# A change to a kernel

A Trainium2 kernel in raw Bass. Each change is traced through the code before it is run; then its result is given, and at the end why.

## The inputs

From the reference program:

~~~python
kernel_name = 'mk_adaln_attn_ffn_d2_seqx_r8_8de148'
~~~

The reference program's inputs, by name, type and shape:

~~~text
x: float32 [16, 128, 128]
cond_1024: float32 [16, 128]
L0_attn_key: float32 [256, 2, 128]
L0_attn_value: float32 [256, 2, 128]
L0_attn_in_proj_weight: float32 [384, 128]
L0_attn_out_weight: float32 [128, 128]
L0_cond2_weight_matrix: float32 [256, 128]
L0_cond2_W_proj: float32 [128, 128]
L0_cond2_b_proj: float32 [128]
L0_ffn_W_fc: float32 [512, 128]
L0_ffn_b_fc: float32 [512]
L0_ffn_A_fc: float32 [16, 128]
L0_ffn_B_fc: float32 [512, 16]
L0_ffn_W_proj: float32 [128, 512]
L0_ffn_b_proj: float32 [128]
L0_ffn_A_proj: float32 [16, 512]
L0_ffn_B_proj: float32 [128, 16]
L1_cond_Wx: float32 [128, 128]
L1_cond_Wh: float32 [128, 128]
L1_cond_b: float32 [128]
L1_attn_w_a: float32 [128, 128]
L1_attn_w_x: float32 [128, 128]
L1_attn_w_out: float32 [128, 64]
L1_attn_mat_v_real: float32 [64, 64]
L1_attn_mat_v_imag: float32 [64, 64]
L1_attn_last_hidden_real: float32 [64]
L1_attn_last_hidden_imag: float32 [64]
L1_cond2_Wxz: float32 [128, 128]
L1_cond2_bxz: float32 [128]
L1_cond2_Whz: float32 [128, 128]
L1_cond2_bhz: float32 [128]
L1_cond2_Wxr: float32 [128, 128]
L1_cond2_bxr: float32 [128]
L1_cond2_Whr: float32 [128, 128]
L1_cond2_bhr: float32 [128]
L1_cond2_Wxh: float32 [128, 128]
L1_cond2_bxh: float32 [128]
L1_cond2_Whh: float32 [128, 128]
L1_cond2_bhh: float32 [128]
L1_cond2_Whq: float32 [128, 128]
L1_cond2_bhq: float32 [128]
L1_ffn_Win: float32 [128, 64]
L1_ffn_bin_: float32 [64]
L1_ffn_W1: float32 [64, 16]
L1_ffn_b1: float32 [64, 16]
L1_ffn_W2: float32 [64, 16]
L1_ffn_b2: float32 [64]
L1_ffn_Wout: float32 [64, 128]
L1_ffn_bout: float32 [128]
~~~

## The kernel

This version passes the check below. Parts that the changes do not touch are left out, as marked.

~~~python
from contextlib import ExitStack
import numpy as np
import concourse.bass as bass
import concourse.mybir as mybir
F32 = mybir.dt.float32
F16 = mybir.dt.float16
BF16 = mybir.dt.bfloat16
I32 = mybir.dt.int32
ACT = mybir.ActivationFunctionType
ALU = mybir.AluOpType
AX = mybir.AxisListType
B, T, D = 16, 128, 128
TOK = B * T
NH, HD = 16, 8
F = 512
FB = F // 128
R = 16
NI = 64
NK = 8
CT = 8
CH = CT * B
NCH = T // CT
TILE = 512
NT = TOK // TILE
HB = B // 2
NEWTON_PER_CHUNK = 2
NEWTON_PER_TILE = (4, 3, 3, 0)
RSQRT_MAGIC = float(0x5f3759df)
RSQRT_STEPS = 3
QMAX = 127.0
ROUND = 12582912.0
def bc(ap, axis, n):
    v = ap.unsqueeze(axis)
    return v.to_broadcast(list(v.shape[:axis]) + [n] + list(v.shape[axis + 1:]))
def build(nc, d, out):
    with ExitStack() as ctx:
        def sb(name, shape, dt=F32):
            return ctx.enter_context(nc.sbuf_tensor(name, shape, dt))
        def sem(name):
            return ctx.enter_context(nc.semaphore(name))
        psum = ctx.enter_context(nc.psum_tensor("psum", [128, 8, 512], F32))
        bank = [psum[:, i, :] for i in range(8)]
        x_all = sb("x_all", [128, TOK])
        cond = sb("cond", [128, B])
        w_qkv = sb("w_qkv", [128, 3, 128])
        w_o = sb("w_o", [128, 128])
        ident = sb("ident", [128, 128])
        ones = sb("ones", [128, 128])
        kmask = sb("kmask", [128, 8])
        vmask = sb("vmask", [128, 8])
        rep_f = sb("rep_f", [128, CT, 128])
        rep = sb("rep", [128, CT, 128], BF16)
        c2_w = sb("c2_w", [128, 3, 128])
        c2_b = sb("c2_b", [128, 1])
        w_ff = sb("w_ff", [128, 2, F])
        a_ff = sb("a_ff", [R, 128 + F])
        b_ff = sb("b_ff", [R, F + 128])
        bias_ff = sb("bias_ff", [128, FB + 1])
# ... lines 59 to 81 left out
        smax = sb("smax", [128, NT, TILE // B])
        ssum = sb("ssum", [128, NT, TILE // B])
        srec = sb("srec", [128, NT, TILE // B])
        qin = sb("qin", [128, 2, CH])
        q_par = sb("q_par", [128, 2, 2, CH])
        kbd = sb("kbd", [128, 2, CT, 8, 16])
        v_s = sb("v_s", [128, 2, 3, 128], BF16)
        v_r1 = sb("v_r1", [128, 128])
        v_r2 = sb("v_r2", [128, 128])
        vbd = sb("vbd", [128, 2, CT * 2, 8, 8])
        pmax = sb("pmax", [128, NH])
        pshift = sb("pshift", [128, NH, 16])
        probs = sb("probs", [128, NH, 16])
        psumr = sb("psumr", [128, NH])
        prec = sb("prec", [128, NH])
# ... lines 97 to 161 left out
        relu = sb("relu", [128, NK, 2 * CH])
        w2_d = sb("w2_d", [128, NK, 64])
        g_s = sb("g_s", [128, 2 * CH])
        ld_w, ld_u, ld_att, ld_ff, ld_v, ld_rec, ld_l1 = (
            sem(n) for n in ("ld_w", "ld_u", "ld_att", "ld_ff", "ld_v", "ld_rec", "ld_l1"))
        ld_x = [sem("ld_x" + str(t)) for t in range(NT)]
        zeros_set, rep_set, q_setup, h0_set, s_div = (sem(n) for n in ("zeros_set", "rep_set", "q_setup", "h0_set", "s_div"))
        (c_prod, c_sum, c_max, c_sub, c_exp, c_tot, c_rec, c_wts) = (
            sem(n) for n in ("c_prod", "c_sum", "c_max", "c_sub", "c_exp", "c_tot", "c_rec", "c_wts"))
        (w_abs, w_max, w_row, w_top, w_diag, w_spread, w_scale, w_quot, w_err, w_lora, w_effs) = (sem(n) for n in (
            "w_abs", "w_max", "w_row", "w_top", "w_diag", "w_spread", "w_scale", "w_quot", "w_err", "w_lora", "w_effs"))
        (u_1, u_g, u_2, u_w, n_sq, n_fro, n_neg, n_sum, n_rec, n_x0) = (sem(n) for n in (
            "u_1", "u_g", "u_2", "u_w", "n_sq", "n_fro", "n_neg", "n_sum", "n_rec", "n_x0"))
        (s_qin, s_qk, s_v, s_qpar, s_kbd, s_v1, s_v2, s_vs, s_vrep, s_vbd, s_sc, s_pmax, s_psub, s_exp, s_psum, s_prec,
         s_pt, s_ptb, s_pv, s_att, s_attt, s_attc, s_o, s_res) = (sem(n) for n in (
             "s_qin", "s_qk", "s_v", "s_qpar", "s_kbd", "s_v1", "s_v2", "s_vs", "s_vrep", "s_vbd", "s_sc", "s_pmax",
             "s_psub", "s_exp", "s_psum", "s_prec", "s_pt", "s_ptb", "s_pv", "s_att", "s_attt", "s_attc", "s_o",
             "s_res"))
        (n_t, n_d, n_x, n_ev) = (sem(n) for n in ("n_t", "n_d", "n_x", "n_ev"))
        (f_lg, f_lgc, f_fc, f_ge, f_pr, f_x) = (sem(n) for n in ("f_lg", "f_lgc", "f_fc", "f_ge", "f_pr", "f_x"))
        (split_w, split_b, split_c, r_mm, r_h16, r_h, r_low) = (
            sem(n) for n in ("split_w", "split_b", "split_c", "r_mm", "r_h16", "r_h", "r_low"))
# ... lines 184 to 194 left out
        def _(sp):
            def load_x(t):
                at = slice(TILE * t, TILE * t + TILE)
                sp.dma_start(x_all[:, at], d["x"][:, at]).then_inc(ld_x[t], 16)
            load_x(0)
            load_x(1)
            for dst, src in ((w_qkv[:, :, :], "w_qkv"), (kmask[:, :], "kmask"), (vmask[:, :], "vmask")):
                sp.dma_start(dst, d[src]).then_inc(ld_att, 16)
            for dst, src in ((ident[:, :], "ident"), (w_ff[:, :, :], "w_ff")):
                sp.dma_start(dst, d[src]).then_inc(ld_w, 16)
            for dst, src in ((rep_f[:, :, :], "rep"), (w_o[:, :], "w_o")):
                sp.dma_start(dst, d[src]).then_inc(ld_att, 16)
            load_x(2)
            load_x(3)
            for dst, src in ((a_ff[:, :], "a_ff"), (b_ff[:, :], "b_ff"), (bias_ff[:, :], "bias_ff")):
                sp.dma_start(dst, d[src]).then_inc(ld_ff, 16)
            sp.dma_start(w_rec[:, :, :], d["w_rec"]).then_inc(ld_rec, 16)
            for dst, src in ((w_rnn[:, :], "w_rnn"), (w_ax[:, :, :], "w_ax"),
                             (w_out2[:, :], "w_out2"), (v_ri[:, :, :], "v_ri"), (h0_ri[:, :], "h0_ri"),
                             (w_gx[:, :, :], "w_gx"), (b_gx[:, :, :], "b_gx"), (b_rnn[:, :], "b_rnn"), (w_q[:, :], "w_q"),
                             (b_q[:, :], "b_q"), (w_in[:, :], "w_in"), (b_in[:, :], "b_in"), (w1[:, :], "w1"),
                             (b1[:, :], "b1"), (w2[:, :], "w2"), (b2[:, :], "b2"), (w_y[:, :], "w_y"),
                             (b_y[:, :], "b_y")):
                sp.dma_start(dst, d[src]).then_inc(ld_l1, 16)
            with sp.Fori(0, NCH // 2) as p:
                sp.wait_ge(q_x, 2 * p + 2)
                sp.dma_start(out[:, bass.ds(p * 2 * CH, 2 * CH)],
                             x_all[:, bass.ds(p * 2 * CH, 2 * CH)]).then_inc(stored, 16)
            sp.wait_ge(stored, 16 * (NCH // 2))
        W_LOADS, U_LOADS, ATT_LOADS, FF_LOADS, V_LOADS, L1_LOADS = 16 * 2, 16 * 3, 16 * 5, 16 * 3, 16 * 2, 16 * 18
        @block.gpsimd
        def _(pool):
            pool.memset(ones[:, :], 1.0).then_inc(zeros_set, 1)
            pool.memset(q_par[:, :, :, :], 0.0).then_inc(zeros_set, 1)
            pool.memset(pt_par[:, :, :, :], 0.0).then_inc(zeros_set, 1)
            pool.memset(vinv_r[:, :], 0.0).then_inc(zeros_set, 1)
            pool.memset(vinv_i[:, :], 0.0).then_inc(zeros_set, 1)
            pool.memset(s_end[:, :, :], 0.0).then_inc(zeros_set, 1)
            pool.memset(s_all[:, :, :, :], 0.0).then_inc(zeros_set, 1)
            pool.memset(keep[:, :, :], 0.0).then_inc(zeros_set, 1)
            pool.wait_ge(ld_att, ATT_LOADS)
            pool.tensor_copy(rep[:, :, :], rep_f[:, :, :]).then_inc(rep_set, 1)
            pool.wait_ge(ld_rec, 16)
            pool.tensor_copy(w_hi[:, :, :], w_rec[:, :, :]).then_inc(split_w, 1)
            pool.wait_ge(split_w, 1)
            pool.tensor_tensor(w_lo[:, :, :], w_rec[:, :, :], w_hi[:, :, :], ALU.subtract).then_inc(split_w, 1)
            pool.wait_ge(ld_w, W_LOADS)
            pool.wait_ge(ld_l1, L1_LOADS)
            pool.wait_ge(split_w, 2)
            for i, half in enumerate((slice(0, 64), slice(64, 128))):
                if i:
                    pool.wait_ge(w2_set, 1)
                pool.tensor_tensor(w2_d[half, :, :], bc(ident[half, half], 1, NK), bc(w2[half, :], 2, 64),
                                   ALU.mult).then_inc(w2_set, 1)
            pool.wait_ge(w2_set, 2)
            pool.memset(ones_b[:, :], 1.0).then_inc(split_b, 1)
            pool.tensor_copy(b_s[:, 0, :, :], b_gx[:, :, :]).then_inc(split_b, 1)
            pool.wait_ge(split_b, 2)
            pool.tensor_tensor(b_r1[:, :, :], b_gx[:, :, :], b_s[:, 0, :, :], ALU.subtract).then_inc(split_b, 1)
            pool.wait_ge(split_b, 3)
            pool.tensor_copy(b_s[:, 1, :, :], b_r1[:, :, :]).then_inc(split_b, 1)
            pool.wait_ge(split_b, 4)
            pool.tensor_tensor(b_s[:, 2, :, :], b_r1[:, :, :], b_s[:, 1, :, :], ALU.subtract).then_inc(split_b, 1)
        ZEROS = 8
        NEWTONS = NEWTON_PER_CHUNK * NCH + sum(NEWTON_PER_TILE)
        def newtons_before(t):
            return NEWTON_PER_CHUNK * NCH + sum(NEWTON_PER_TILE[:t])
        def fc_psum(t, k):
            return bank[2 + k] if t == 0 else bank[2 + k % 2]
        def proj_psum(t):
            return bank[6] if t < NT - 1 else bank[7]
        FFN_AT = ({1: (2, 3), 2: (4, 5), 3: (6, 7)}, {5: (0,), 6: (1,)})
        RELU_AT = ({0: (6,), 1: (7,)}, {4: (0,), 5: (1, 2), 6: (3, 4), 7: (5,)})
        def gate(w, par):
            return bank[2 * par + w % 2][:, CH * (w // 2):CH * (w // 2) + CH]
        @block.tensor
        def _(pe):
            pe.wait_ge(zeros_set, 1)
            def cond_sum(t):
                pe.wait_ge(c_prod, t + 1)
                pe.matmul(bank[t][:, :], ones[:, :], prod[:, t, :], start=True, stop=True).then_inc(c_sum, 1)
            pe.wait_ge(ld_u, U_LOADS)
            pe.matmul(bank[5][:, 0:B], c2_w[:, 0, :], cond[:, :], start=True, stop=True).then_inc(u_1, 1)
            cond_sum(0)
# ... lines 279 to 283 left out
            def low_rank():
                pe.wait_ge(ld_ff, FF_LOADS)
                pe.wait_ge(s_psub, NCH)
                pe.matmul(bank[2][:, :], a_ff[:, 0:128], b_ff[:, 0:F], start=True, stop=True).then_inc(w_lora, 1)
                for k in range(FB):
                    mm = pe.matmul(bank[3][:, 128 * k:128 * k + 128], a_ff[:, 128 + 128 * k:256 + 128 * k],
                                   b_ff[:, F:F + 128], start=True, stop=True)
                mm.then_inc(w_lora, 1)
            def newton_t(n):
                if isinstance(n, int) and n == 0:
                    pe.wait_ge(n_x0, 1)
                else:
                    pe.wait_ge(n_ev, n)
                pe.matmul(bank[7][:, 0:128], a_t[:, :], xx[:, 0, :], start=True, stop=True).then_inc(n_t, 1)
            def newton_x(n):
                pe.wait_ge(n_d, n + 1)
                pe.matmul(bank[7][:, 128:256], xx[:, 1, :], dd[:, :], start=True, stop=True)
                pe.matmul(bank[7][:, 256:384], dd[:, :], xx[:, 1, :], start=True, stop=True).then_inc(n_x, 1)
            def qk(c, par):
                pe.wait_ge(s_qin, c + 1)
                if not (isinstance(c, int) and c == 0):
                    pe.wait_ge(s_kbd, c)
                pe.matmul(bank[4][:, 0:128], w_qkv[:, 0, :], qin[:, par, :], start=True, stop=True)
                pe.matmul(bank[4][:, 128:256], w_qkv[:, 1, :], qin[:, par, :], start=True, stop=True).then_inc(s_qk, 1)
            def v_(c, par):
                if isinstance(c, int) and c == 0:
                    pe.wait_ge(u_w, 1)
                elif not (isinstance(c, int) and c == 1):
                    pe.wait_ge(s_ptb, 2 * c - 2)
                pe.matmul(bank[5][:, 256:384], qin[:, par, :], w_qkv[:, 2, :],
                          start=True, stop=True).then_inc(s_v, 1)
            def ff_logits(t):
                pe.wait_ge(s_res, NCH // NT * (t + 1))
                if t == 0:
                    pe.wait_ge(s_vbd, 2 * NCH)
                if t >= 1:
                    pe.wait_ge(f_lgc, t)
                pe.matmul(bank[0][:, :], c2_w[:, 2, :], x_all[:, TILE * t:TILE * t + TILE],
                          start=True, stop=True).then_inc(f_lg, 1)
            def attn_o(b):
                pe.wait_ge(s_attc, b + 1)
                pe.matmul(bank[6][:, 256:384], w_o[:, :], attn_t[:, :], start=True, stop=True).then_inc(s_o, 1)
            def attention(c, par, front, back, ahead, ahead2):
                n, odd, b = NEWTON_PER_CHUNK * c, 1 - par, c - 1
                if front:
                    pe.wait_ge(s_kbd, c + 1)
                    if back:
                        pe.wait_ge(s_vs, c + 1)
                if back:
                    pe.wait_ge(s_exp, c)
                    for h in range(2):
                        mm = pe.transpose(bank[5][:, 128 * h:128 * h + 128], probs[:, 8 * h:8 * h + 8, :], ident[:, :])
                    mm.then_inc(s_pt, 1)
                if front:
                    for g in range(4):
                        for h in range(2):
                            for o in range(2):
                                mm = pe.matmul(psum[32 * g:32 * g + 32, 2 + h, 0:128],
                                               q_par[64 * h:64 * h + 64, par, o, 32 * g:32 * g + 32],
                                               kbd[64 * h:64 * h + 64, par, 2 * g + o, :, :],
                                               start=(o == 0), stop=(o == 1))
                    mm.then_inc(s_sc, 1)
                if not (isinstance(c, int) and c < 2):
                    attn_o(c - 2)
                if back:
                    newton_x(n - 1)
                if ahead:
                    qk(c + 1, odd)
                if not front:
                    low_rank()
                if front:
                    pe.wait_ge(s_vs, c + 1)
                    if back:
                        pe.wait_ge(s_vbd, 2 * c)
                    for pos in range(CT):
                        for part in range(3):
                            mm = pe.matmul(bank[pos // 4][:, 128 * (pos % 4):128 * (pos % 4) + 128],
                                           rep[:, pos, :], v_s[:, par, part, :],
                                           start=(part == 0), stop=(part == 2))
                        if pos % 4 == 3:
                            mm.then_inc(s_vrep, 1)
                        if pos == 3:
                            newton_t(n)
                if ahead:
                    v_(c + 1, odd)
                if back:
                    pe.wait_ge(s_ptb, 2 * c)
                    pe.wait_ge(s_vbd, 2 * c)
                if front:
                    newton_x(n)
                if not front:
                    pe.wait_ge(s_res, c - 1)
                if back:
                    for g in range(4):
                        for h in range(2):
                            for o in range(2):
                                mm = pe.matmul(bank[6][32 * g:32 * g + 32, 64 * h:64 * h + 64],
                                               pt_par[:, o, h, 32 * g:32 * g + 32],
                                               vbd[:, odd, 2 * (2 * g + o) + h, :, :],
                                               start=(o == 0), stop=(o == 1))
                    mm.then_inc(s_pv, 1)
                if not front:
                    ff_logits(0)
                if front:
                    newton_t(n + 1)
                if back:
                    pe.wait_ge(s_att, c)
                    pe.transpose(bank[6][:, 128:256], attn[:, :, :], ident[:, :]).then_inc(s_attt, 1)
                if not front:
                    attn_o(c - 1)
            pe.wait_ge(ld_att, ATT_LOADS)
            qk(0, 0)
            v_(0, 0)
            pe.wait_ge(ld_w, W_LOADS)
            pe.wait_ge(w_max, 1)
            pe.matmul(bank[6][0:2, 0:128], wmax[:, :], ident[:, :], start=True, stop=True).then_inc(w_row, 1)
            cond_sum(2)
            pe.wait_ge(w_diag, 1)
            pe.matmul(bank[6][:, 128:130], ones[0:2, :], wdiag[:, :], start=True, stop=True).then_inc(w_spread, 1)
            cond_sum(3)
            pe.wait_ge(zeros_set, ZEROS)
            pe.wait_ge(rep_set, 1)
            pe.wait_ge(c_sub, NT)
            run_attention(pe, attention)
            def ff_fc(t, k):
                pe.wait_ge(f_lgc, t + 1)
                if t >= 1:
                    pe.wait_ge(f_ge, FB * t + k - 1)
                pe.matmul(fc_psum(t, k)[:, :], w_eff[:, 0, 128 * k:128 * k + 128], logits[:, t % 2, :],
                          start=True, stop=True).then_inc(f_fc, 1)
            def ff_proj(t, k):
# ... lines 415 to 419 left out
                if k == FB - 1:
                    mm.then_inc(f_pr, 1)
            def ff_step(t, j):
                n, newtons = newtons_before(t), NEWTON_PER_TILE[t] > 0
# ... lines 424 to 454 left out
            def out_weights():
                pe.wait_ge(n_ev, NEWTONS)
                for k in range(2):
                    mm = pe.matmul(bank[7][:, 128 * k:128 * k + 128], v_ri[:, k, :], w_out2[0:64, :],
                                   start=True, stop=True)
                mm.then_inc(o_mm, 1)
# ... lines 461 to 465 left out
            def bias(ps, w, first):
                for part in range(3):
                    pe.matmul(ps, b_s[:, part, w, :], ones_b[:, :], start=(first and part == 0), stop=False,
                              skip_group_check=True)
            def rnn_in(k, par):
                pe.matmul(bank[5][:, CH * par:CH * par + CH], w_rnn[:, :], x_all[:, bass.ds(k * CH, CH)],
                          start=True, stop=False, skip_group_check=True)
            def gate_x(w, par, c):
                pe.matmul(gate(w, par), w_gx[:, w, :], x_all[:, bass.ds(c * CH, CH)], start=False,
                          stop=False, skip_group_check=True)
# ... lines 476 to 482 left out
            def nothing():
                pass
# ... lines 485 to 491 left out
            def scan_y(parts):
                for w in parts:
                    mm = pe.matmul(bank[6][:, 0:CH], g_out[:, w, :], s_all[:, w, :, :], start=(w == 0), stop=(w == 2))
                if 2 in parts:
                    mm.then_inc(y_mm, 1)
# ... lines 497 to 590 left out
        def _(act):
            for dst, src in ((cond[:, :], "cond"), (c2_w[:, :, :], "c2_w"), (c2_b[:, :], "c2_b")):
                act.dma_start(dst, d[src]).then_inc(ld_u, 16)
            for dst, src in ((a_t[:, :], "a_t"), (a_n[:, :], "a_n")):
                act.dma_start(dst, d[src]).then_inc(ld_v, 16)
            act.wait_ge(ld_u, U_LOADS)
            act.wait_ge(u_1, 1)
            act.activation(u_c2[:, :], bank[5][:, 0:B], ACT.Gelu, bias=c2_b[:, 0:1]).then_inc(u_g, 1)
            def cond_exp(t):
                act.wait_ge(c_sub, t + 1)
                act.activation(wts[:, TILE * t:TILE * t + TILE], prod[:, t, :], ACT.Exp,
                               scale=float(D) ** -0.5).then_inc(c_exp, 1)
            def newton_ev(n):
                act.wait_ge(n_x, n + 1)
                act.activation(xx[:, :, :], bank[7][:, 128:384], ACT.Copy).then_inc(n_ev, 1)
            def q_parts(c, par):
                act.wait_ge(s_qk, c + 1)
                for o in range(2):
                    src = bank[4][:, 0:CH].rearrange("p (g o s) -> p g o s", g=4, o=2)[:, :, o, :]
                    dst = q_par[:, par, o, :].rearrange("p (g o s) -> p g o s", g=4, o=2)[:, :, o, :]
                    act.activation(dst, src, ACT.Copy).then_inc(s_qpar, 1)
            def k_heads(c, par, heads):
                for h in heads:
                    op = act.activation(kbd[:, par, :, h, :], bank[4][:, 128:256].rearrange("p (o s) -> p o s", o=CT),
                                        ACT.Copy, scale=kmask[:, h:h + 1])
                    if h == 7:
                        op.then_inc(s_kbd, 1)
            def attention(c, par, front, back, ahead, ahead2):
                n, odd = NEWTON_PER_CHUNK * c, 1 - par
                if back:
                    act.wait_ge(s_pt, c)
                    for o in range(2):
                        src = bank[5][:, 0:256].rearrange("p (h g o s) -> p h g o s", h=2, g=4, o=2)[:, :, :, o, :]
                        dst = pt_par[:, o, :, :].rearrange("p h (g o s) -> p h g o s", g=4, o=2)[:, :, :, o, :]
                        act.activation(dst, src, ACT.Copy).then_inc(s_ptb, 1)
                    newton_ev(n - 1)
                if front:
                    act.wait_ge(s_psub, c + 1)
                    if back:
                        act.wait_ge(s_psum, c)
                    act.activation(probs[:, :, :], pshift[:, :, :], ACT.Exp, scale=HD ** -0.5).then_inc(s_exp, 1)
                if ahead:
                    q_parts(c + 1, odd)
                    k_heads(c + 1, odd, range(4))
                if front:
                    newton_ev(n)
                if ahead:
                    k_heads(c + 1, odd, range(4, 8))
                if back:
                    act.wait_ge(s_attt, c)
                    act.activation(attn_t[:, :], bank[6][:, 128:256], ACT.Copy).then_inc(s_attc, 1)
            cond_exp(0)
            cond_exp(1)
            act.wait_ge(ld_w, W_LOADS)
            act.activation(wabs[:, :, :], w_ff[:, :, :], ACT.Abs).then_inc(w_abs, 1)
            act.wait_ge(zeros_set, ZEROS)
            act.wait_ge(ld_att, ATT_LOADS)
            q_parts(0, 0)
            k_heads(0, 0, range(8))
            cond_exp(2)
            cond_exp(3)
            run_attention(act, attention)
            def ff_gelu(t, k):
                act.wait_ge(f_fc, FB * t + k + 1)
                if t >= 2 and k == 0:
                    act.wait_ge(f_pr, t - 1)
                act.activation(g_ff[:, t % 2, k, :], fc_psum(t, k)[:, :], ACT.Gelu,
                               bias=bias_ff[:, k:k + 1]).then_inc(f_ge, 1)
# ... lines 659 to 667 left out
            def ff_step(t, j):
                if NEWTON_PER_TILE[t] and j in (2, 4, 6):
                    newton_ev(newtons_before(t) + j // 2 - 1)
                if 2 <= j < 2 + FB:
                    ff_gelu(t, j - 2)
            act.wait_ge(ld_l1, L1_LOADS)
            act.wait_ge(h0_set, 2)
            def square_step(c1, i):
                act.wait_ge(a_y, (RSQRT_STEPS + 1) * c1 + i + 1)
                act.activation(rsq_t[:, :, :], rsq[:, :, :], ACT.Square).then_inc(a_yy, 1)
# ... lines 678 to 748 left out
        def _(dve):
            def weights_max():
                dve.wait_ge(w_abs, 1)
                dve.wait_ge(ld_w, W_LOADS)
                dve.tensor_reduce(wmax[:, :], wabs[:, :, :], AX.X, ALU.max).then_inc(w_max, 1)
            def weights_top():
                dve.wait_ge(w_row, 1)
                dve.tensor_reduce(wtop[:, :], bank[6][0:2, 0:128], AX.X, ALU.max).then_inc(w_top, 1)
                dve.wait_ge(w_top, 1)
                dve.tensor_scalar(wdiag[:, :], ident[0:2, 0:2], wtop[:, 0:1], None, ALU.mult).then_inc(w_diag, 1)
            def weights_scale():
                dve.wait_ge(w_spread, 1)
                top = bank[6][:, 128:130]
                dve.tensor_scalar(wrem[:, 0, :], top, 1.0 / QMAX, None, ALU.mult).then_inc(s_div, 1)
                dve.wait_ge(s_div, 1)
                dve.scalar_tensor_tensor(wrem[:, 1, :], wrem[:, 0, :], -QMAX - 1, top, ALU.mult, ALU.add).then_inc(s_div, 1)
                dve.wait_ge(s_div, 2)
                dve.tensor_tensor(wrem[:, 2, :], wrem[:, 1, :], wrem[:, 0, :], ALU.add).then_inc(s_div, 1)
                dve.wait_ge(s_div, 3)
                dve.scalar_tensor_tensor(wscale[:, :], wrem[:, 2, :], 1.0 / QMAX, wrem[:, 0, :],
                                         ALU.mult, ALU.add).then_inc(w_scale, 1)
                dve.wait_ge(w_scale, 1)
                dve.reciprocal(winv[:, :], wscale[:, :]).then_inc(s_div, 1)
                dve.wait_ge(s_div, 4)
            def weights_round():
                for k in range(2):
                    dve.tensor_scalar(wq[:, k, :], w_ff[:, k, :], winv[:, k:k + 1], None, ALU.mult).then_inc(w_quot, 1)
                dve.wait_ge(w_quot, 2)
                dve.tensor_scalar(wq2[:, :, :], wq[:, :, :], ROUND, ROUND, ALU.add, ALU.subtract).then_inc(q_setup, 1)
# ... lines 778 to 784 left out
            def newton_norm():
                dve.wait_ge(ld_v, V_LOADS)
                dve.tensor_tensor(dd[:, :], a_n[:, :], a_n[:, :], ALU.mult).then_inc(n_sq, 1)
                dve.wait_ge(n_sq, 1)
# ... lines 789 to 791 left out
            def by_b(ap):
                return ap.rearrange("p (t b) -> p t b", b=B)
            def cond_prod(t):
                dve.wait_ge(ld_x[t], 16)
                dve.tensor_tensor(by_b(prod[:, t, :]), by_b(x_all[:, TILE * t:TILE * t + TILE]),
                                  bc(cond[:, :], 1, TILE // B), ALU.mult).then_inc(c_prod, 1)
            def cond_shift(t):
                dve.wait_ge(c_sum, t + 1)
                dve.tensor_reduce(smax[:, t, :], by_b(bank[t][:, :]), AX.X, ALU.max).then_inc(c_max, 1)
                dve.wait_ge(c_max, t + 1)
                dve.tensor_tensor(by_b(prod[:, t, :]), by_b(bank[t][:, :]), bc(smax[:, t, :], 2, B),
                                  ALU.subtract).then_inc(c_sub, 1)
            def cond_norm(t):
                dve.wait_ge(c_exp, t + 1)
# ... lines 806 to 809 left out
                dve.wait_ge(c_rec, t + 1)
                dve.tensor_tensor(wt, wt, bc(srec[:, t, :], 2, B), ALU.mult).then_inc(c_wts, 1)
            def newton_d(n):
                dve.wait_ge(n_t, n + 1)
                dve.scalar_tensor_tensor(dd[:, :], bank[7][:, 0:128], -1.0, two_i[:, :],
                                         ALU.mult, ALU.add).then_inc(n_d, 1)
            def q_in(c, par):
                dve.tensor_tensor(qin[:, par, :], x_all[:, bass.ds(c * CH, CH)], wts[:, bass.ds(c * CH, CH)],
                                  ALU.mult).then_inc(s_qin, 1)
            def v_part(c, par, step):
                v = bank[5][:, 256:384]
                if step == 0:
                    dve.wait_ge(s_v, c + 1)
                    dve.tensor_copy(v_s[:, par, 0, :], v).then_inc(s_v1, 1)
                if step == 1:
                    dve.wait_ge(s_v1, 2 * c + 1)
                    dve.tensor_tensor(v_r1[:, :], v, v_s[:, par, 0, :], ALU.subtract).then_inc(s_v1, 1)
                if step == 2:
                    dve.wait_ge(s_v1, 2 * c + 2)
                    dve.tensor_copy(v_s[:, par, 1, :], v_r1[:, :]).then_inc(s_v2, 1)
                if step == 3:
                    dve.wait_ge(s_v2, c + 1)
                    dve.tensor_tensor(v_s[:, par, 2, :], v_r1[:, :], v_s[:, par, 1, :], ALU.subtract).then_inc(s_vs, 1)
            def attn_out(b):
                dve.wait_ge(s_prec, b + 1)
                dve.wait_ge(s_pv, b + 1)
                dve.tensor_tensor(attn[:, :, :], bank[6][:, 0:128].rearrange("p (h e) -> p h e", h=NH),
                                  bc(prec[:, :], 2, HD), ALU.mult).then_inc(s_att, 1)
            def residual(b):
                dve.wait_ge(s_o, b + 1)
                xb = x_all[:, bass.ds(b * CH, CH)]
                dve.tensor_tensor(xb, bank[6][:, 256:384], xb, ALU.add).then_inc(s_res, 1)
            def v_heads(c, par, k):
                dve.wait_ge(s_vrep, 2 * c + k + 1)
                dve.tensor_tensor(vbd[:, par, 8 * k:8 * k + 8, :, :],
                                  bank[k][:, :].rearrange("p (o h e) -> p o h e", o=8, h=8),
                                  bc(bc(vmask[:, :], 1, 8), 3, 8), ALU.mult).then_inc(s_vbd, 1)
            def ff_in(t):
                dve.wait_ge(f_lg, t + 1)
                if t >= 2:
                    dve.wait_ge(f_fc, FB * (t - 1))
                dve.tensor_tensor(by_b(logits[:, t % 2, :]), by_b(bank[0][:, :]), bc(u_pr[:, :], 1, TILE // B),
                                  ALU.add).then_inc(f_lgc, 1)
            def attention(c, par, front, back, ahead, ahead2):
                n, odd = NEWTON_PER_CHUNK * c, 1 - par
                if back:
                    dve.wait_ge(s_exp, c)
                    dve.tensor_reduce(psumr[:, :], probs[:, :, :], AX.X, ALU.add).then_inc(s_psum, 1)
                if ahead2:
                    q_in(c + 2, par)
                if front:
                    dve.wait_ge(s_sc, c + 1)
                    sc = psum[:, 2:4, 0:128].rearrange("p k (h t) -> p k h t", h=8)
                    dve.tensor_reduce(pmax[:, :].rearrange("p (k h) -> p k h", k=2), sc, AX.X, ALU.max).then_inc(s_pmax, 1)
                if back:
                    dve.wait_ge(s_psum, c)
                    dve.reciprocal(prec[:, :], psumr[:, :]).then_inc(s_prec, 1)
                if front:
                    dve.wait_ge(s_pmax, c + 1)
                    dve.tensor_tensor(pshift[:, :, :].rearrange("p (k h) t -> p k h t", k=2), sc,
                                      bc(pmax[:, :].rearrange("p (k h) -> p k h", k=2), 3, 16),
                                      ALU.subtract).then_inc(s_psub, 1)
                if not (isinstance(c, int) and c < 2):
                    residual(c - 2)
                if front:
                    newton_d(n)
                    v_heads(c, par, 0)
                if ahead:
                    v_part(c + 1, odd, 0)
                if not front:
                    dve.wait_ge(q_setup, 4)
                    for k in range(2):
                        dve.wait_ge(w_lora, k + 1)
                        dve.scalar_tensor_tensor(w_eff[:, k, :], bank[2 + k][:, :], 2.0, wq[:, k, :],
                                                 ALU.mult, ALU.add).then_inc(w_effs, 1)
                if back:
                    attn_out(c - 1)
                if not front:
                    ff_in(0)
                if ahead:
                    v_part(c + 1, odd, 1)
                    v_part(c + 1, odd, 2)
                    v_part(c + 1, odd, 3)
                if front:
                    v_heads(c, par, 1)
                if not front:
                    residual(c - 1)
                if front:
                    newton_d(n + 1)
# ... lines 899 to 906 left out
                if isinstance(c, int) and c == NCH - 1:
                    dve.wait_ge(w_err, 2)
                    dve.tensor_tensor(wq[:, :, :], w_ff[:, :, :], wq2[:, :, :], ALU.add).then_inc(q_setup, 1)
                if isinstance(c, int) and c == NCH - 2:
                    dve.tensor_copy(c_hi[:, :], cond[:, :]).then_inc(split_c, 1)
                    dve.wait_ge(split_c, 1)
                    dve.tensor_tensor(c_lo[:, :], cond[:, :], c_hi[:, :], ALU.subtract).then_inc(split_c, 1)
            dve.wait_ge(ld_u, U_LOADS)
            cond_prod(0)
            newton_norm()
            cond_prod(1)
            cond_shift(0)
            dve.wait_ge(u_2, 1)
            dve.tensor_copy(u_pr[:, :], bank[5][:, B:2 * B]).then_inc(u_w, 1)
            dve.wait_ge(n_sum, 1)
            dve.reciprocal(fro[:, 1:2], bank[7][:, 0:1]).then_inc(n_rec, 1)
# ... lines 923 to 930 left out
            q_in(1, 1)
            weights_max()
            cond_prod(2)
            weights_top()
            dve.tensor_scalar(two_i[:, :], ident[:, :], 2.0, None, ALU.mult).then_inc(q_setup, 1)
            dve.wait_ge(zeros_set, ZEROS)
            for step in range(4):
                v_part(0, 0, step)
            cond_prod(3)
            weights_scale()
            cond_shift(2)
            cond_shift(3)
            dve.wait_ge(ld_att, ATT_LOADS)
            dve.wait_ge(q_setup, 1)
            run_attention(dve, attention)
            def ff_out(t):
                dve.wait_ge(f_pr, t + 1)
                xt = x_all[:, TILE * t:TILE * t + TILE]
                dve.scalar_tensor_tensor(xt, proj_psum(t)[:, :], bias_ff[:, FB:FB + 1], xt,
                                         ALU.add, ALU.add).then_inc(f_x, 1)
            dve.wait_ge(ld_l1, L1_LOADS)
            dve.tensor_copy(h0_3[:, 1:3], h0_ri[:, :]).then_inc(h0_set, 1)
            dve.tensor_scalar(h0_3[:, 0:1], h0_ri[:, 1:2], -1.0, None, ALU.mult).then_inc(h0_set, 1)
            for i in range(NEWTON_PER_TILE[0]):
                newton_d(newtons_before(0) + i)
# ... lines 956 to 963 left out
            def inverse():
                dve.wait_ge(zeros_set, ZEROS)
                dve.wait_ge(n_ev, NEWTONS)
                dve.tensor_copy(vinv_r[0:64, 0:64], xx[0:64, 1, 0:64]).then_inc(v_inv, 1)
# ... lines 968 to 977 left out
            def magnitude(c1):
                dve.wait_ge(a_sq, c1 + 1)
                dve.tensor_tensor(mag[:, :, :], ax2[:, :, 0, :], ax2[:, :, 1, :], ALU.add).then_inc(a_mag, 1)
            def rsqrt_guess(c1):
                dve.wait_ge(a_mag, c1 + 1)
                dve.tensor_scalar(rsq[:, :, :].bitcast(I32), mag[:, :, :].bitcast(I32), -0.5, RSQRT_MAGIC,
                                  ALU.mult, ALU.add).then_inc(a_y, 1)
            def rsqrt_u(c1, i):
                dve.wait_ge(a_yy, RSQRT_STEPS * c1 + i + 1)
                dve.scalar_tensor_tensor(rsq_u[:, :, :], rsq_t[:, :, :], -0.5, mag[:, :, :],
                                         ALU.mult, ALU.mult).then_inc(a_myy, 1)
            def rsqrt_y(c1, i):
                dve.wait_ge(a_myy, RSQRT_STEPS * c1 + i + 1)
                dve.scalar_tensor_tensor(rsq[:, :, :], rsq_u[:, :, :], 1.5, rsq[:, :, :],
                                         ALU.add, ALU.mult).then_inc(a_y, 1)
            def scan_root(c1):
                dve.wait_ge(a_y, (RSQRT_STEPS + 1) * (c1 + 1))
                dve.tensor_tensor(root[:, :, :], mag[:, :, :], rsq[:, :, :], ALU.mult).then_inc(a_root, 1)
            def scan_inputs(c1, par):
                dve.wait_ge(a_root, c1 + 1)
                dve.wait_ge(a_cp, c1 + 1)
                dve.tensor_tensor(xc[:, par, 1:3, 1:CT + 1, :].rearrange("p c t b -> p c (t b)"), ax[:, 1, :, :],
                                  bc(root[:, 1, :], 1, 2), ALU.mult).then_inc(a_xc, 1)
            def a_denominator(c1):
                dve.wait_ge(a_mag, c1 + 1)
                dve.tensor_scalar(den_a[:, :], mag[:, 0, :], 1.0, None, ALU.add).then_inc(a_den, 1)
            def a_inverse(c1, half):
                dve.wait_ge(a_den, c1 + 1)
                at = slice(NI // 2 * half, NI // 2 * half + NI // 2)
                dve.reciprocal(inv_a[:, at], den_a[:, at]).then_inc(a_inv, 1)
            def gate_factor(c1):
                dve.wait_ge(a_inv, 2 * c1 + 2)
                dve.tensor_tensor(fac_a[:, :], root[:, 0, :], inv_a[:, :], ALU.mult).then_inc(a_fac, 1)
# ... lines 1011 to 1018 left out
            def scan_start(c2):
                dve.wait_ge(u_cp, c2 + 1)
                dve.tensor_tensor(s_w[:, :, :], s_end[:, :, :], u_first[:, :, :], ALU.add).then_inc(s_init, 1)
                dve.wait_ge(s_init, c2 + 1)
                dve.wait_ge(a_a4, c2 + 1)
# ... lines 1024 to 1036 left out
            def result(pair, half):
                dve.wait_ge(q_mm, pair + 1)
                at = bass.ds(pair * 2 * CH + half * CH, CH)
                dve.scalar_tensor_tensor(x_all[:, at], bank[7][:, 256 + CH * half:256 + CH * half + CH], b_y[:, 0:1],
                                         x_all[:, at], ALU.add, ALU.add).then_inc(q_x, 1)
            def scan_all(c2, h):
                dve.wait_ge(s_m, CT * c2 + CT)
                rows = slice(64 * h, 64 * h + 64)
                m = m3[rows, :, :, :].rearrange("p (t b) c k -> p k c t b", t=CT)
                dve.tensor_tensor(s_all[rows, 0:2, :, HB * h:HB * h + HB], m[:, 0], m[:, 1], ALU.add).then_inc(s_s, 1)
# ... lines 1047 to 1155 left out
def run_attention(eng, attention):
    def one(c):
        attention(c, c % 2, c < NCH, c >= 1, c + 1 < NCH, c + 2 < NCH)
    for c in range(NT - 1):
        one(c)
    with eng.Fori(1, NCH // 2 - 2) as i:
        attention(2 * i + 1, 1, True, True, True, True)
        attention(2 * i + 2, 0, True, True, True, True)
    for c in range(NCH - 3, NCH + 1):
        one(c)
def run_ticks(eng, tick):
    def one(k):
        tick(k, k % 2, k < NCH, 1 <= k <= NCH, 2 <= k <= NCH + 1, 3 <= k <= NCH + 2, 4 <= k <= NCH + 3,
             5 <= k <= NCH + 4, (k - 5) // 2)
# ... lines 1170 to 1176 left out
def kernel(**inputs):
# ... lines 1178 to 1187 left out
    rep = (p[:, None, None] % 16 == p[None, None, :] % 16) & (p[:, None, None] // 16 == np.arange(CT)[None, :, None])
# ... lines 1189 to 1227 left out
    d = {k: nc.dram_tensor("in_" + k, v.shape, mybir.dt.from_np(v.dtype), kind="ExternalInput").ap()
         for k, v in arrays.items()}
    out = nc.dram_tensor("out_t", (D, TOK), F32, kind="ExternalOutput").ap()
# ... lines 1231 to 1234 left out
~~~

## The check

Each version is built for the chip and then run in the instruction-level simulator with its race detector on. The run must end, and the outputs must be finite and agree with the reference within bounds. A version can fail by a data race, a semaphore race, a deadlock, NaN or inf, wrong values, a read of memory that it has not written, or a refusal by the build. The simulator fills memory that was never written with NaN and refuses most reads of bytes that still belong to an earlier tile. The race detector takes semaphore waits and drains, with what follows from them, as order. Queue order serves between TensorE's matmuls and transposes, except in the row-tile case below; on another engine it does not order a compute instruction's write after an earlier compute instruction's read, whatever the distance. It also counts as data races, when nothing orders them, two engines on one PSUM bank and 32-partition quadrant, reads included; two matmuls from different row tiles of one tiling mode into one bank and quadrant; and two Pool instructions in which different Q7 cores both read or both write the same 16 partitions, the cores being counted from each operand's start partition. A wait on an engine's compute instruction covers its earlier compute instructions. Most reads of SBUF or PSUM bytes last written under another tensor's name are refused, padding included.

## Change 1, to the kernel above

~~~diff
--- before.py
+++ after.py
@@ -48,8 +48,6 @@
         ones = sb("ones", [128, 128])
         kmask = sb("kmask", [128, 8])
         vmask = sb("vmask", [128, 8])
-        rep_f = sb("rep_f", [128, CT, 128])
-        rep = sb("rep", [128, CT, 128], BF16)
         c2_w = sb("c2_w", [128, 3, 128])
         c2_b = sb("c2_b", [128, 1])
         w_ff = sb("w_ff", [128, 2, F])
@@ -85,9 +83,7 @@
         qin = sb("qin", [128, 2, CH])
         q_par = sb("q_par", [128, 2, 2, CH])
         kbd = sb("kbd", [128, 2, CT, 8, 16])
-        v_s = sb("v_s", [128, 2, 3, 128], BF16)
-        v_r1 = sb("v_r1", [128, 128])
-        v_r2 = sb("v_r2", [128, 128])
+        kv = sb("kv", [128, 2, 2, CH])
         vbd = sb("vbd", [128, 2, CT * 2, 8, 8])
         pmax = sb("pmax", [128, NH])
         pshift = sb("pshift", [128, NH, 16])
@@ -165,16 +161,16 @@
         ld_w, ld_u, ld_att, ld_ff, ld_v, ld_rec, ld_l1 = (
             sem(n) for n in ("ld_w", "ld_u", "ld_att", "ld_ff", "ld_v", "ld_rec", "ld_l1"))
         ld_x = [sem("ld_x" + str(t)) for t in range(NT)]
-        zeros_set, rep_set, q_setup, h0_set, s_div = (sem(n) for n in ("zeros_set", "rep_set", "q_setup", "h0_set", "s_div"))
+        zeros_set, q_setup, h0_set, s_div = (sem(n) for n in ("zeros_set", "q_setup", "h0_set", "s_div"))
         (c_prod, c_sum, c_max, c_sub, c_exp, c_tot, c_rec, c_wts) = (
             sem(n) for n in ("c_prod", "c_sum", "c_max", "c_sub", "c_exp", "c_tot", "c_rec", "c_wts"))
         (w_abs, w_max, w_row, w_top, w_diag, w_spread, w_scale, w_quot, w_err, w_lora, w_effs) = (sem(n) for n in (
             "w_abs", "w_max", "w_row", "w_top", "w_diag", "w_spread", "w_scale", "w_quot", "w_err", "w_lora", "w_effs"))
         (u_1, u_g, u_2, u_w, n_sq, n_fro, n_neg, n_sum, n_rec, n_x0) = (sem(n) for n in (
             "u_1", "u_g", "u_2", "u_w", "n_sq", "n_fro", "n_neg", "n_sum", "n_rec", "n_x0"))
-        (s_qin, s_qk, s_v, s_qpar, s_kbd, s_v1, s_v2, s_vs, s_vrep, s_vbd, s_sc, s_pmax, s_psub, s_exp, s_psum, s_prec,
+        (s_qin, s_qkv, s_kv, s_qpar, s_kbd, s_vrep, s_vbd, s_sc, s_pmax, s_psub, s_exp, s_psum, s_prec,
          s_pt, s_ptb, s_pv, s_att, s_attt, s_attc, s_o, s_res) = (sem(n) for n in (
-             "s_qin", "s_qk", "s_v", "s_qpar", "s_kbd", "s_v1", "s_v2", "s_vs", "s_vrep", "s_vbd", "s_sc", "s_pmax",
+             "s_qin", "s_qkv", "s_kv", "s_qpar", "s_kbd", "s_vrep", "s_vbd", "s_sc", "s_pmax",
              "s_psub", "s_exp", "s_psum", "s_prec", "s_pt", "s_ptb", "s_pv", "s_att", "s_attt", "s_attc", "s_o",
              "s_res"))
         (n_t, n_d, n_x, n_ev) = (sem(n) for n in ("n_t", "n_d", "n_x", "n_ev"))
@@ -202,8 +198,7 @@
                 sp.dma_start(dst, d[src]).then_inc(ld_att, 16)
             for dst, src in ((ident[:, :], "ident"), (w_ff[:, :, :], "w_ff")):
                 sp.dma_start(dst, d[src]).then_inc(ld_w, 16)
-            for dst, src in ((rep_f[:, :, :], "rep"), (w_o[:, :], "w_o")):
-                sp.dma_start(dst, d[src]).then_inc(ld_att, 16)
+            sp.dma_start(w_o[:, :], d["w_o"]).then_inc(ld_att, 16)
             load_x(2)
             load_x(3)
             for dst, src in ((a_ff[:, :], "a_ff"), (b_ff[:, :], "b_ff"), (bias_ff[:, :], "bias_ff")):
@@ -221,7 +216,7 @@
                 sp.dma_start(out[:, bass.ds(p * 2 * CH, 2 * CH)],
                              x_all[:, bass.ds(p * 2 * CH, 2 * CH)]).then_inc(stored, 16)
             sp.wait_ge(stored, 16 * (NCH // 2))
-        W_LOADS, U_LOADS, ATT_LOADS, FF_LOADS, V_LOADS, L1_LOADS = 16 * 2, 16 * 3, 16 * 5, 16 * 3, 16 * 2, 16 * 18
+        W_LOADS, U_LOADS, ATT_LOADS, FF_LOADS, V_LOADS, L1_LOADS = 16 * 2, 16 * 3, 16 * 4, 16 * 3, 16 * 2, 16 * 18
         @block.gpsimd
         def _(pool):
             pool.memset(ones[:, :], 1.0).then_inc(zeros_set, 1)
@@ -232,8 +227,6 @@
             pool.memset(s_end[:, :, :], 0.0).then_inc(zeros_set, 1)
             pool.memset(s_all[:, :, :, :], 0.0).then_inc(zeros_set, 1)
             pool.memset(keep[:, :, :], 0.0).then_inc(zeros_set, 1)
-            pool.wait_ge(ld_att, ATT_LOADS)
-            pool.tensor_copy(rep[:, :, :], rep_f[:, :, :]).then_inc(rep_set, 1)
             pool.wait_ge(ld_rec, 16)
             pool.tensor_copy(w_hi[:, :, :], w_rec[:, :, :]).then_inc(split_w, 1)
             pool.wait_ge(split_w, 1)
@@ -255,6 +248,21 @@
             pool.tensor_copy(b_s[:, 1, :, :], b_r1[:, :, :]).then_inc(split_b, 1)
             pool.wait_ge(split_b, 4)
             pool.tensor_tensor(b_s[:, 2, :, :], b_r1[:, :, :], b_s[:, 1, :, :], ALU.subtract).then_inc(split_b, 1)
+            def k_heads(c, par):
+                pool.wait_ge(s_kv, c + 1)
+                if not (isinstance(c, int) and c < 2):
+                    pool.wait_ge(s_sc, c - 1)
+                pool.tensor_tensor(kbd[:, par, :, :, :],
+                                   bc(kv[:, par, 0, :].rearrange("p (o s) -> p o s", o=CT), 2, 8),
+                                   bc(bc(kmask[:, :], 1, CT), 3, 16), ALU.mult).then_inc(s_kbd, 1)
+            def attention(c, par, front, back, ahead, ahead2):
+                if ahead:
+                    pool.wait_ge(s_kbd, c + 1)
+                    k_heads(c + 1, 1 - par)
+            pool.wait_ge(ld_att, ATT_LOADS)
+            pool.wait_ge(split_b, 5)
+            k_heads(0, 0)
+            run_attention(pool, attention)
         ZEROS = 8
         NEWTONS = NEWTON_PER_CHUNK * NCH + sum(NEWTON_PER_TILE)
         def newtons_before(t):
@@ -299,19 +307,14 @@
                 pe.wait_ge(n_d, n + 1)
                 pe.matmul(bank[7][:, 128:256], xx[:, 1, :], dd[:, :], start=True, stop=True)
                 pe.matmul(bank[7][:, 256:384], dd[:, :], xx[:, 1, :], start=True, stop=True).then_inc(n_x, 1)
-            def qk(c, par):
+            def qkv(c, par):
                 pe.wait_ge(s_qin, c + 1)
                 if not (isinstance(c, int) and c == 0):
-                    pe.wait_ge(s_kbd, c)
-                pe.matmul(bank[4][:, 0:128], w_qkv[:, 0, :], qin[:, par, :], start=True, stop=True)
-                pe.matmul(bank[4][:, 128:256], w_qkv[:, 1, :], qin[:, par, :], start=True, stop=True).then_inc(s_qk, 1)
-            def v_(c, par):
-                if isinstance(c, int) and c == 0:
-                    pe.wait_ge(u_w, 1)
-                elif not (isinstance(c, int) and c == 1):
-                    pe.wait_ge(s_ptb, 2 * c - 2)
-                pe.matmul(bank[5][:, 256:384], qin[:, par, :], w_qkv[:, 2, :],
-                          start=True, stop=True).then_inc(s_v, 1)
+                    pe.wait_ge(s_kv, c)
+                for i in range(3):
+                    mm = pe.matmul(bank[4][:, 128 * i:128 * i + 128], w_qkv[:, i, :], qin[:, par, :],
+                                   start=True, stop=True)
+                mm.then_inc(s_qkv, 1)
             def ff_logits(t):
                 pe.wait_ge(s_res, NCH // NT * (t + 1))
                 if t == 0:
@@ -327,8 +330,9 @@
                 n, odd, b = NEWTON_PER_CHUNK * c, 1 - par, c - 1
                 if front:
                     pe.wait_ge(s_kbd, c + 1)
-                    if back:
-                        pe.wait_ge(s_vs, c + 1)
+                    pe.wait_ge(s_qpar, 2 * c + 2)
+                if isinstance(c, int) and c == 1:
+                    pe.wait_ge(u_w, 1)
                 if back:
                     pe.wait_ge(s_exp, c)
                     for h in range(2):
@@ -348,24 +352,19 @@
                 if back:
                     newton_x(n - 1)
                 if ahead:
-                    qk(c + 1, odd)
+                    qkv(c + 1, odd)
                 if not front:
                     low_rank()
                 if front:
-                    pe.wait_ge(s_vs, c + 1)
                     if back:
                         pe.wait_ge(s_vbd, 2 * c)
                     for pos in range(CT):
-                        for part in range(3):
-                            mm = pe.matmul(bank[pos // 4][:, 128 * (pos % 4):128 * (pos % 4) + 128],
-                                           rep[:, pos, :], v_s[:, par, part, :],
-                                           start=(part == 0), stop=(part == 2))
+                        mm = pe.transpose(bank[pos // 4][:, 128 * (pos % 4):128 * (pos % 4) + 128],
+                                          bc(kv[:, par, 1, 16 * pos:16 * pos + 16], 1, 8), ident[:, :])
                         if pos % 4 == 3:
                             mm.then_inc(s_vrep, 1)
                         if pos == 3:
                             newton_t(n)
-                if ahead:
-                    v_(c + 1, odd)
                 if back:
                     pe.wait_ge(s_ptb, 2 * c)
                     pe.wait_ge(s_vbd, 2 * c)
@@ -392,8 +391,7 @@
                 if not front:
                     attn_o(c - 1)
             pe.wait_ge(ld_att, ATT_LOADS)
-            qk(0, 0)
-            v_(0, 0)
+            qkv(0, 0)
             pe.wait_ge(ld_w, W_LOADS)
             pe.wait_ge(w_max, 1)
             pe.matmul(bank[6][0:2, 0:128], wmax[:, :], ident[:, :], start=True, stop=True).then_inc(w_row, 1)
@@ -402,7 +400,6 @@
             pe.matmul(bank[6][:, 128:130], ones[0:2, :], wdiag[:, :], start=True, stop=True).then_inc(w_spread, 1)
             cond_sum(3)
             pe.wait_ge(zeros_set, ZEROS)
-            pe.wait_ge(rep_set, 1)
             pe.wait_ge(c_sub, NT)
             run_attention(pe, attention)
             def ff_fc(t, k):
@@ -604,17 +601,16 @@
                 act.wait_ge(n_x, n + 1)
                 act.activation(xx[:, :, :], bank[7][:, 128:384], ACT.Copy).then_inc(n_ev, 1)
             def q_parts(c, par):
-                act.wait_ge(s_qk, c + 1)
+                act.wait_ge(s_qkv, c + 1)
                 for o in range(2):
                     src = bank[4][:, 0:CH].rearrange("p (g o s) -> p g o s", g=4, o=2)[:, :, o, :]
                     dst = q_par[:, par, o, :].rearrange("p (g o s) -> p g o s", g=4, o=2)[:, :, o, :]
                     act.activation(dst, src, ACT.Copy).then_inc(s_qpar, 1)
-            def k_heads(c, par, heads):
-                for h in heads:
-                    op = act.activation(kbd[:, par, :, h, :], bank[4][:, 128:256].rearrange("p (o s) -> p o s", o=CT),
-                                        ACT.Copy, scale=kmask[:, h:h + 1])
-                    if h == 7:
-                        op.then_inc(s_kbd, 1)
+            def kv_parts(c, par):
+                if not (isinstance(c, int) and c < 2):
+                    act.wait_ge(s_kbd, c - 1)
+                    act.wait_ge(s_vrep, 2 * c - 2)
+                act.activation(kv[:, par, :, :], bank[4][:, 128:384], ACT.Copy).then_inc(s_kv, 1)
             def attention(c, par, front, back, ahead, ahead2):
                 n, odd = NEWTON_PER_CHUNK * c, 1 - par
                 if back:
@@ -630,12 +626,10 @@
                         act.wait_ge(s_psum, c)
                     act.activation(probs[:, :, :], pshift[:, :, :], ACT.Exp, scale=HD ** -0.5).then_inc(s_exp, 1)
                 if ahead:
+                    kv_parts(c + 1, odd)
                     q_parts(c + 1, odd)
-                    k_heads(c + 1, odd, range(4))
                 if front:
                     newton_ev(n)
-                if ahead:
-                    k_heads(c + 1, odd, range(4, 8))
                 if back:
                     act.wait_ge(s_attt, c)
                     act.activation(attn_t[:, :], bank[6][:, 128:256], ACT.Copy).then_inc(s_attc, 1)
@@ -646,7 +640,7 @@
             act.wait_ge(zeros_set, ZEROS)
             act.wait_ge(ld_att, ATT_LOADS)
             q_parts(0, 0)
-            k_heads(0, 0, range(8))
+            kv_parts(0, 0)
             cond_exp(2)
             cond_exp(3)
             run_attention(act, attention)
@@ -816,20 +810,6 @@
             def q_in(c, par):
                 dve.tensor_tensor(qin[:, par, :], x_all[:, bass.ds(c * CH, CH)], wts[:, bass.ds(c * CH, CH)],
                                   ALU.mult).then_inc(s_qin, 1)
-            def v_part(c, par, step):
-                v = bank[5][:, 256:384]
-                if step == 0:
-                    dve.wait_ge(s_v, c + 1)
-                    dve.tensor_copy(v_s[:, par, 0, :], v).then_inc(s_v1, 1)
-                if step == 1:
-                    dve.wait_ge(s_v1, 2 * c + 1)
-                    dve.tensor_tensor(v_r1[:, :], v, v_s[:, par, 0, :], ALU.subtract).then_inc(s_v1, 1)
-                if step == 2:
-                    dve.wait_ge(s_v1, 2 * c + 2)
-                    dve.tensor_copy(v_s[:, par, 1, :], v_r1[:, :]).then_inc(s_v2, 1)
-                if step == 3:
-                    dve.wait_ge(s_v2, c + 1)
-                    dve.tensor_tensor(v_s[:, par, 2, :], v_r1[:, :], v_s[:, par, 1, :], ALU.subtract).then_inc(s_vs, 1)
             def attn_out(b):
                 dve.wait_ge(s_prec, b + 1)
                 dve.wait_ge(s_pv, b + 1)
@@ -874,8 +854,6 @@
                 if front:
                     newton_d(n)
                     v_heads(c, par, 0)
-                if ahead:
-                    v_part(c + 1, odd, 0)
                 if not front:
                     dve.wait_ge(q_setup, 4)
                     for k in range(2):
@@ -886,10 +864,6 @@
                     attn_out(c - 1)
                 if not front:
                     ff_in(0)
-                if ahead:
-                    v_part(c + 1, odd, 1)
-                    v_part(c + 1, odd, 2)
-                    v_part(c + 1, odd, 3)
                 if front:
                     v_heads(c, par, 1)
                 if not front:
@@ -934,8 +908,6 @@
             weights_top()
             dve.tensor_scalar(two_i[:, :], ident[:, :], 2.0, None, ALU.mult).then_inc(q_setup, 1)
             dve.wait_ge(zeros_set, ZEROS)
-            for step in range(4):
-                v_part(0, 0, step)
             cond_prod(3)
             weights_scale()
             cond_shift(2)
~~~

### Trace

1. Hunks in order.
- Buffers: `rep_f`, `rep`, `v_s`, `v_r1`, `v_r2` go; `kv` [128, 2, 2, CH] F32 arrives.
- Semaphores: `rep_set`, `s_qk`, `s_v`, `s_v1`, `s_v2`, `s_vs` go; `s_qkv`, `s_kv` arrive.
- Loads: the `rep` load goes, and `ATT_LOADS` becomes 16 * 4.
- Pool: the copy to `rep` goes; `k_heads` and a `run_attention` are added, writing `kbd` from `kv` and `kmask` and incrementing `s_kbd`.
- PE: `qk` and `v_` merge into `qkv`, bank 4 columns 0:384. `attention` gains waits on `s_qpar` and `u_w`, loses `s_vs`, and copies v by 8 transposes into banks 0 and 1.
- ACT: `k_heads` goes; `kv_parts` copies bank 4 columns 128:384 to `kv`. It is called before `q_parts` in `attention` and after it in the setup.
- DVE: `v_part` and its calls go.

2. Load count. `w_qkv`, `kmask`, `vmask` and `w_o` are four DMAs of 16, so `ld_att` reaches 64, which is the new `ATT_LOADS`. No printed line still names `rep`'s SBUF tensor.

3. Value of the new v path. `qkv` with i = 2 gives w_v.T @ qin, so v features lie on partitions and tokens on columns. The transpose of `bc(kv[:, par, 1, 16*pos:16*pos+16], 1, 8)` gives out[16r + s, n] = kv[n, 16pos + s]. The removed matmul selected tokens with p % 16 == m % 16 and p // 16 == pos, which is the same value. The operand is [128, 8, 16] fp32, the shape of `probs[:, 8*h:8*h+8, :]`, with a zero step on one dim. The output is 128 fp32 columns, inside one bank.

4. Pool operand legality. All three operands of `k_heads` are SBUF, fp32, [128, 8, 8, 16], start partition 0: three free dims. GpSimd touches no PSUM here. Does the element placement match? kbd[p, o, h, s] = kv[p, 16o + s] * kmask[p, h], as the removed ACT copies with scale `kmask[:, h:h+1]` gave.

5. Pool ordering. `split_b` gets increments from `ones_b`, `b_s` 0, `b_r1`, `b_s` 1, `b_s` 2: five. `wait_ge(split_b, 5)` therefore covers all earlier Pool work, including the half-partition `w2_d` writes. Between trips, `wait_ge(s_kbd, c + 1)` orders `k_heads(c + 1)` after `k_heads(c)`. Core overlap is closed.

6. Is `kbd` rewritten too early? `k_heads(c)` waits `s_sc >= c - 1`, which is scores of chunks 0 to c-2. For c = 2 that is 1, scores(0), the previous reader of slot 0; for c = 10 it is 9. For c = 15, the last, it is 14. Closed by that wait.

7. Is `kv` rewritten too early? `kv_parts(c)` waits `s_kbd >= c - 1`, so Pool's read for c-2 is done, and `s_vrep >= 2c - 2`, both groups of transposes of c-2. At c = 2 these are 1 and 2. Both readers of the slot are covered. The transposes' read after write is covered by PE's `wait_ge(s_kbd, c + 1)`, since Pool waited `s_kv >= c + 1` first.

8. Does `q_in(c + 2, par)` overwrite `qin` under `qkv(c)` now that `v_part` and its `s_v` wait are gone? At c = 0, DVE has already passed `wait_ge(w_row, 1)`; that PE matmul follows `qkv(0)`, and a wait covers earlier PE instructions. At c = 1, `v_heads(0, 0, 0)` waited `s_vrep >= 1`, and PE issues those transposes after `qkv(1)`. A middle trip is the same with `s_vrep >= 2c`. Closed.

9. Bank 5. Columns B:2B are read by DVE into `u_pr`, which increments `u_w`. PE's first attention transpose into bank 5 is at c = 1, after `wait_ge(u_w, 1)`. That replaces the wait in `v_`.

10. Bank 4, PE overwriting ACT's reads. `qkv(c + 1)` waits `s_kv >= c + 1`, the copy of chunk c. In `attention`, `q_parts(c)` is issued after `kv_parts(c)`, so does `s_kv` leave `q_parts(c)` still reading? PE waited `s_qpar >= 2c + 2` at the top of `attention(c)`, both copies of q for chunk c. Closed in that direction.

11. Bank 4, ACT reading what PE writes. `kv_parts` has no wait on `s_qkv`; only `q_parts` has `act.wait_ge(s_qkv, c + 1)`.
- Setup: `q_parts(0, 0)` comes first and waits `s_qkv >= 1`, so `kv_parts(0, 0)` is ordered.
- ACT `attention(0)`: no back part. It waits `s_psub >= 1`, issues the Exp, then `kv_parts(1, 1)`. With c + 1 = 1 both waits inside are skipped. Only afterwards does `q_parts(1, 1)` wait `s_qkv >= 2`.
- PE `attention(0)`: scores with `s_sc` to 1, then `qkv(1, 1)` after `s_qin >= 2` and `s_kv >= 1`, writing bank 4 columns 0:384.

12. Does `s_psub >= 1` cover `qkv(1)`? DVE's subtraction follows `s_sc >= 1`, whose increment is on the last score matmul, issued before `qkv(1)`. It covers scores(0) and earlier, not `qkv(1)`. DVE's other waits before that point (`s_pmax`) bring nothing later from PE. Nothing orders the ACT read of bank 4 columns 128:384 with the PE write of the same columns.

13. Do later trips gain an order? For c = 4, `kv_parts(5)` waits `s_kbd >= 4` and `s_vrep >= 8`, the transposes of chunk 3, which PE issues before `qkv(5)`. The preceding `newton_ev(n - 1)` waits on `newton_x(n - 1)`, issued just before `qkv(c + 1)`. `s_psub >= 5` reaches only scores(4). The transposes of chunk 4 come after `qkv(5)` but are not waited for. The last, `kv_parts(15)` at c = 14, has the same gap.

14. Kind of failure. PE writes bank 4 and ACT reads it, all four quadrants, unordered: a data race and also two engines on one bank and quadrant. The Trainium skill's PSUM page says such pairs need a semaphore by bank and quadrant. PE's `qkv(1)` may well finish while DVE reduces and subtracts, so values may come out right, but the missing order stays. `s_kv` and `s_qkv` are each incremented by one engine only, so no semaphore race appears.

15. Deadlock. PE at c = 0 needs `s_kbd >= 1`, which Pool gives after DMA loads that wait for nothing and after `s_kv >= 1` from the setup; `qkv(0)` precedes that. No cycle appears. The partly omitted functions named in the task are not needed for steps 11 to 13, except the DVE `attention` tail, whose missing lines lie after the relevant points of trip 0.

16. Weighing. The single fault is `kv_parts(c + 1, odd)` placed before the only wait on `s_qkv`. It is present from chunk 1 on every schedule as an unordered pair. The forecast is a data race on PSUM bank 4 between `qkv(1)` and `kv_parts(1)`.

Verdict before the run: it fails with a data race (chance of passing: 4 in 100).

### Result

The version was refused by the build.

~~~text
AssertionError: matmul: the stationary operand (lhsT) lowers to [[512, 128], [0, 8], [1, 16]], which must be a [K, M] pattern with exactly one free dimension (got 3 dims including the partition dim); slice or rearrange lhsT so its free dims merge (the compiler back end: "RHS AP can only have one free dimension")
  line 404, in _: run_attention(pe, attention)
  line 1132, in run_attention: one(c)
  line 1130, in one: attention(c, c % 2, c < NCH, c >= 1, c + 1 < NCH, c + 2 < NCH)
  line 362, in attention: mm = pe.transpose(bank[pos // 4][:, 128 * (pos % 4):128 * (pos % 4) + 128],
~~~

## Trying a fix

The message rejects the stationary operand of `pe.transpose` at line 362. `bc(kv[:, par, 1, 16 * pos:16 * pos + 16], 1, 8)` lowers to `[[512, 128], [0, 8], [1, 16]]`: 128 partitions, a repeat of step 0 and 16 contiguous tokens. The zero step cannot merge with the unit step, so two free dims remain where one is allowed. `probs[:, 8 * h:8 * h + 8, :]` merges to one run of 128; step 3 compared only shapes. The changed v path can therefore store the eight copies contiguously in SBUF. Pool can write them beside `kbd` from `kv`, keeping the fp32 transposes and the single ACT copy. One slot takes less space than the removed buffers left, but needs an `s_vrep` wait before each rewrite. The fault of step 11 remains as well: `kv_parts` needs `s_qkv` before reading bank 4.

~~~diff
--- before.py
+++ after.py
@@ -85,4 +85,5 @@
         kbd = sb("kbd", [128, 2, CT, 8, 16])
         kv = sb("kv", [128, 2, 2, CH])
+        v_x = sb("v_x", [128, CT, 8, 16])
         vbd = sb("vbd", [128, 2, CT * 2, 8, 8])
         pmax = sb("pmax", [128, NH])
@@ -255,5 +256,9 @@
                 pool.tensor_tensor(kbd[:, par, :, :, :],
                                    bc(kv[:, par, 0, :].rearrange("p (o s) -> p o s", o=CT), 2, 8),
-                                   bc(bc(kmask[:, :], 1, CT), 3, 16), ALU.mult).then_inc(s_kbd, 1)
+                                   bc(bc(kmask[:, :], 1, CT), 3, 16), ALU.mult)
+                if not (isinstance(c, int) and c == 0):
+                    pool.wait_ge(s_vrep, 2 * c)
+                pool.tensor_copy(v_x[:, :, :, :],
+                                 bc(kv[:, par, 1, :].rearrange("p (o s) -> p o s", o=CT), 2, 8)).then_inc(s_kbd, 1)
             def attention(c, par, front, back, ahead, ahead2):
                 if ahead:
@@ -361,5 +366,5 @@
                     for pos in range(CT):
                         mm = pe.transpose(bank[pos // 4][:, 128 * (pos % 4):128 * (pos % 4) + 128],
-                                          bc(kv[:, par, 1, 16 * pos:16 * pos + 16], 1, 8), ident[:, :])
+                                          v_x[:, pos, :, :], ident[:, :])
                         if pos % 4 == 3:
                             mm.then_inc(s_vrep, 1)
@@ -608,4 +613,5 @@
                     act.activation(dst, src, ACT.Copy).then_inc(s_qpar, 1)
             def kv_parts(c, par):
+                act.wait_ge(s_qkv, c + 1)
                 if not (isinstance(c, int) and c < 2):
                     act.wait_ge(s_kbd, c - 1)
~~~

Each `v_x[:, pos, :, :]` is one run of 128 elements. Pool's second instruction raises `s_kbd`, so PE's existing wait covers both outputs; `s_vrep >= 2 * c` frees the slot after the transposes of chunk c - 1, which depend only on an earlier `s_kbd`. The `s_qkv` wait closes the bank 4 race. `v_x` and `kv` take 6 KiB per partition against 8.5 KiB removed. The remaining risk is a lost order in left-out lines or a builder limit on the broadcast copy. Chance of passing: 84 in 100.

The patched version passed the check.

The pass confirms that the materialized operand builds and the patched order suffices; the patched version was not run on a chip. The patch cures the refusal. No run tested the `s_qkv` hunk alone. The single slot gives up overlap of Pool's copy with the previous transposes. "depend only on an earlier `s_kbd`" is false: they also need `s_qpar`, `s_exp` and `s_vbd`. "compared only shapes" is too: step 3 noted "a zero step".

## Why change 1 failed

The rule comes from the build's message: the stationary operand must have exactly one free dimension. The Trainium skill's TensorE page gives a transpose as `out = in.T @ identity` and a matmul as `lhsT.T @ rhs`, so the `bc` view takes the stationary place. Before the change that place held `rep[:, pos, :]`, one contiguous run per partition, so the rule was met.

On a chip. The build refuses this version, so no program exists and nothing reaches a chip.

The trace in hindsight. Step 3 went wrong. It noted the zero step but took a shape equal to that of `probs[:, 8*h:8*h+8, :]` as enough, and closed on values and output width. The `bc` helper and the printed shapes were enough to see that the free dims do not merge.

Step 16's "single fault" is therefore false, and its race could not be met first, since the build comes before any simulation.

The race of steps 11 to 14 holds on the printed lines, but no run showed it, since the version that has it was never simulated. The patched version puts `act.wait_ge(s_qkv, c + 1)` at the top of `kv_parts`, ahead of the read.

To carry over. When a change feeds a broadcast or strided view to a matmul or transpose as its stationary operand, write out the [step, count] pairs and check that the free dims merge into one. A shape that matches an accepted operand does not show this.
